# A change to a kernel

A Trainium2 kernel in raw Bass. Each change is traced through the code before it is run; then its result is given, and at the end why.

## The inputs

From the reference program:

~~~python
kernel_name = 'mk_rec_standalone_d1_rec_r8_160dc5'
~~~

The reference program's inputs, by name, type and shape:

~~~text
r_items: int32 [512, 50]
r_inputs: int32 [512, 50]
r_alias_inputs: int32 [512, 50]
L0_rec_item_features: float32 [12501, 128]
L0_rec_adj_row: int32 [150000]
L0_rec_adj_col: int32 [150000]
L0_rec_adj_val: float32 [150000]
L0_rec_emb: float32 [12501, 128]
L0_rec_w_1: float32 [256, 128]
L0_rec_w_2: float32 [128, 1]
L0_rec_glu1_w: float32 [128, 128]
L0_rec_glu1_b: float32 [128]
L0_rec_glu2_w: float32 [128, 128]
~~~

## The kernel

This version passes the check below. Parts that the changes do not touch are left out, as marked.

~~~python
from contextlib import ExitStack
import concourse.bass as bass
from concourse import mybir
ALU = mybir.AluOpType
ACT = mybir.ActivationFunctionType
AX_X = mybir.AxisListType.X
F32 = mybir.dt.float32
BF16 = mybir.dt.bfloat16
I32 = mybir.dt.int32
I16 = mybir.dt.int16
U8 = mybir.dt.uint8
P = 128
W_K = 12.0
EPS = 1e-12
LAYERS = 2
def ge(eng, sem, value):
    if isinstance(value, int) and value <= 0:
        return
    eng.wait_ge(sem, value)
def recommender_program(nc, items, inputs, alias, features, adj_row, adj_col, adj_val, emb,
                        w_1, w_2, glu1_w, glu1_b, glu2_w, out):
    B, L = items.shape
    N, D = emb.shape
    E = adj_row.shape[0]
    BT = B // P
    BUCKET = 256
    NB = -(-N // BUCKET)
    ROWS = NB * BUCKET
    COLS = E // P
    TAIL = E - COLS * P
    C = 8
    CA = 6
    SG = 8
    GR = -(-(COLS + 1) // (C * SG))
    R = 4
    NK = -(-(SG * C * P + NB * (R - 1)) // (R * P))
    LC = NK * R
    GC = SG * C
    H = GC // 2
    SKIP = NK // 2 + 1
    RANK = 19
    BIG = float(2 ** 23)
    KEPT = 7
    LAST = -(-(COLS + 1 - (GR - 1) * GC) // C)
    NKL = -(-(LAST * C * P + NB * (R - 1)) // (R * P)) // 2 * 2 + 1
    LCL = NKL * R
    SKIPL = NKL // 2 + 1
    FIRST = (LC - LCL) // (2 * R)
    Q = 4
    ECOLS = (GR * SG + Q) * C
# ... lines 51 to 54 left out
    T = 24
    GT = -(-(E + GR * NB * (R - 1)) // P)
    NT = -(-GT // T) * T
    GST = NT // T
    NU = GT + NB - 1
    NP = -(-NU // T) * T
    NST = NP // T
    FAR = float(2 ** 20)
    APART = 5
    assert N + FAR + N < 2 ** 24 and (ROWS + P) <= 2 * L * D and P * NP + P < 2 ** 22
    SR, PR, LEAD = 8, 6, 6
    LINE = 4 * D
    HALF, AT_ONCE = P // 2, 32
    NOWN = GST - 2
    M = 4
    NU = -(-NU // M) * M
    PER = NU // M
    RING = 4 * T
    BEHIND = RING - (NB - 1)
    GRP4 = 4
    NGRP = -(-GT // GRP4)
    KEEP = NOWN // 4
    RW = 2 * L * D + D
    LATE, LATE_END = 4, 2
    assert T % M == 0 and NP - T < NU <= NP and NT - T < GT <= NT - GRP4 and BEHIND > (LATE + 4) * GRP4 and NOWN == GST - 2
    def passes_of(c):
        return min(T, NU - T * c) if isinstance(c, int) else T
    OPEN, NORMS = 5, 8
    GRP = 7
# ... lines 84 to 86 left out
    LOOP = 2 * min(NST // 2 - 1, L // 2, NB // 2)
    LG = 4
    NG = -(-L // LG)
    NR = 4
    NS = -(-N // 512)
    REM = N - (NS - 1) * 512
    TURN = (NG + 1) // 2
    AT_A = -(-NS // (NG - TURN - 1))
    assert TURN < NG - 1 and AT_A * (NG - TURN - 1) >= NS
    PC = [NP // 3 * n for n in range(4)]
    HELD = "a column is held between 0 and N - 1, and an unused slot's is its tile's number, below NT <= N; a line has 512 bytes"
    FITS = "a tile's offset is 256 times the buckets that begin at or before it, less one: 0 to ROWS - 256"
    def is_own(j):
        return j % T == T - 1 and 1 <= j // T <= NOWN
    def landed_of(layer, gi):
        c, q = divmod(gi, T // GRP4)
        whole = [16 * sum(1 for k in range(GST) for j in range(T * k + GRP4 * q, min(T * k + GRP4 * q + GRP4, GT)) if not is_own(j))]
        return layer * whole[0] + 16 * sum(1 for k in range(c + 1) for j in range(T * k + GRP4 * q, min(T * k + GRP4 * q + GRP4, GT))
                                           if not is_own(j))
    assert T % 4 == 0 and NP % 3 == 0 and NP // 3 <= 512 and NP - P * (NP // P) > 0 and P + NB - 1 <= 2 * P
    HERE = "a pass's tile has its rows in one of RING slots: 0 to RING - 1, times D"
    with ExitStack() as ctx:
        def sb(name, shape, dt=F32):
            return ctx.enter_context(nc.sbuf_tensor(name, shape, dt))
        def sem(name):
            return ctx.enter_context(nc.semaphore(name))
        slots = nc.dram_tensor("sorted_edges", [NT * P // R, 2 * R], F32).ap()
        table1 = nc.dram_tensor("table1", [ROWS, D], F32).ap()
        combined = nc.dram_tensor("combined", [ROWS + P * APART, D], F32).ap()
# ... lines 116 to 119 left out
        at = [0]
        def carve(base, words, dt=F32):
            v = base[:, at[0]:at[0] + words]
            at[0] += words
            return v if dt == F32 else v.bitcast(dt)
# ... lines 125 to 146 left out
        blank = ring[:, at[0] - NK * P:at[0] - NK * P + 2 * NT].rearrange("p (x w) -> p x w", w=2)
        assert 2 * NT <= NK * P + GR * NB
        gofs = carve(ring, GR * NB).rearrange("p (g b) -> p g b", g=GR)
        delta = carve(ring, GR * (NB + 1)).rearrange("p (g b) -> p g b", g=GR)
        dstep = carve(ring, GR * (NB + 1)).rearrange("p (g b) -> p g b", g=GR)
# ... lines 152 to 186 left out
        seq = ring[:, 0:2 * L * D].rearrange("p (h l d) -> p h l d", h=2, l=L)
        stage = store[:, RW:RW + 4 * 512 * 2]
        ostage = stage[:, :].rearrange("p (s n) -> p s n", s=4)
        sqj = stage[:, 4 * D:6 * D].rearrange("p (q d) -> p q d", q=2)
        ident = sb("ident", [P, P])
        ones = sb("ones", [P, P])
        onesb = sb("onesb", [P, P], BF16)
        lower = sb("lower", [P, P], BF16)
        iota_r = sb("iota_r", [P, BUCKET])
        shared = sb("shared", [P, NB * (GC + GC // 2 + 2) // 2 + 1])
        at[0] = 0
        iota_bc = carve(shared, NB * GC // 2, BF16).rearrange("p (b t) -> p b t", t=GC)
        carry = carve(shared, NB * (GC // 2 + 2) // 2, BF16).rearrange("p (b t) -> p b t", t=GC // 2 + 2)
        at[0] = 0
        onehot = carve(shared, SR * BUCKET).rearrange("p (s r) -> p s r", r=BUCKET)
        low_i = shared[:, 0:-(-NT // P) * P].bitcast(I32).rearrange("p (m s) -> p m s", s=P)
        assert at[0] <= NB * (GC + GC // 2 + 2) // 2
        iota_l = sb("iota_l", [P, L])
        gate = sb("gate", [P, 3])
        toti = sb("toti", [P, NB], I32)
        toti2 = sb("toti2", [P, NB], I32)
        tot = sb("tot", [P, NB])
        ginv2 = sb("ginv2", [P, 2 * NB])
        plan = sb("plan", [P, 5, NB])
        bound = sb("bound", [P, 3, NB])
        bstep = sb("bstep", [P, 3, NB])
        coef = sb("coef", [P, 5])
        cum = sb("cum", [P, NB])
        start = sb("start", [P, NB])
        picked = sb("picked", [P, P])
        at[0] = 0
        counts = [carve(stage, GR * NB, dt).rearrange("p (g b) -> p g b", b=NB) for dt in (F32, I32, F32, F32)]
        gcnt, gpad_i, gpad, gcum = counts
        at[0] = 0
        lane = carve(stage, NB * GC // 2, I16).rearrange("p (b t) -> p b t", t=GC)
        summed = carve(stage, NB * (GC // 2 + 2) // 2, I16).rearrange("p (b t) -> p b t", t=GC // 2 + 2)
        block_at_l = carve(stage, NKL * P)
        assert at[0] <= 4 * 512 * 2
        block_id_l = sb("block_id_l", [P, NKL])
        lstart = sb("lstart", [P, GR, NB + 1])
        lscol = sb("lscol", [NB + 1, GR])
        dscol = sb("dscol", [NB + 1, GR])
        dsnow = sb("dsnow", [NB + 1, 1])
        block_id = sb("block_id", [P, NK])
        block_to = sb("block_to", [P, 2, NK], I32)
        iota_p = sb("iota_p", [P, P])
        moved = sb("moved", [P, 2, LC, 2])
        mlo = sb("mlo", [P, 2 * T])
# ... lines 235 to 278 left out
        bank = [ctx.enter_context(nc.psum_tensor(f"bank{i}", [P, 512], F32)) for i in range(8)]
        row_p = bank[0][:, 0:P]
        row_c = bank[1][:, 0:LC]
        def in_bank(bt, k, q):
            return bank[q + (2 * (k % 2) if bt == 0 else 0)]
        def two_steps(k):
            return [j for j in (2 * k, 2 * k + 1) if j < NG]
        def chunks(k):
            return range(AT_A * (k - TURN - 1), min(NS, AT_A * (k - TURN))) if k > TURN else range(0)
        def score_bank(bt, n):
            return bank[((5, 6) if bt < BT - 1 or n < 2 else ((5, 6), (0, 1), (2, 3))[n // 2 % 3])[n % 2]]
        def octv(b):
            return bank[b][:, 0:NB * C].rearrange("p (b t) -> p b t", t=C)
        def group_bank(g):
            return bank[4 + 2 * (g % 2)]
# ... lines 294 to 298 left out
        s_blank = sem("s_blank")
# ... lines 300 to 308 left out
        s_ls = sem("s_ls")
        s_lc = sem("s_lc")
        s_lcc = sem("s_lcc")
# ... lines 312 to 356 left out
        s_wTc = sem("s_wTc")
# ... lines 358 to 394 left out
        FULL, LEFT = N // BUCKET, N % BUCKET
# ... lines 396 to 400 left out
        kept = acc[:, 0:KEPT * NB * GC // 2].bitcast(BF16).rearrange("p (g b t) -> p g b t", g=KEPT, t=GC)
# ... lines 402 to 404 left out
        def _(sp):
            sp.wait_ge(s_init, 3)
            for n, (dst, src) in enumerate(((e_row, adj_row), (e_col, adj_col), (e_val, adj_val))):
                sp.dma_start(dst[:, 0:COLS], src[0:COLS * P].rearrange("(p t) -> p t", t=COLS)).then_inc(s_edge, 16)
                sp.dma_start(dst[0:TAIL, COLS:COLS + 1],
                             src[COLS * P:E].rearrange("(p t) -> p t", t=1)).then_inc(s_edge, 16)
            sp.wait_ge(s_blank, 2)
            sp.dma_start(slots.rearrange("(p x) w -> p (x w)", p=P), blank.rearrange("p x w -> p (x w)")).then_inc(s_zero, 16)
            sp.wait_ge(s_free, GR + 3)
            lines = slots.rearrange("(j x) w -> j (x w)", x=P // R)
# ... lines 415 to 425 left out
            def own_rows(source, first, h):
                for a in range(0, HALF, AT_ONCE):
                    _, starts = nc.values_load_multi_w_load_instructions(
                        own_at[2 * h:2 * h + 1, bass.ds(first + a, AT_ONCE)], engines=[mybir.EngineType.SP],
                        min_val=0, max_val=LINE * (N - 1), skip_runtime_bounds_check_because=HELD)
                    for p, begin in enumerate(starts):
                        sp.dma_start(msg_bytes[h][a + p:a + p + 1, :],
                                     source[bass.ds(begin, LINE)].rearrange("(o b) -> o b", o=1)).then_inc(s_line[h], 16)
            def own_tile(layer, source, r, h):
                if not (isinstance(r, int) and r < 4):
                    sp.wait_ge(s_mm[M - 1], r * (T // M) + (PER * layer - T // M))
                own_rows(source, (r - h) * (HALF // 4) - (0 if h else HALF), h)
            def own_tiles(layer, source):
                if layer:
                    sp.wait_ge(s_t1w, 16 * (NB // GRP))
                for r in range(1, 4):
                    own_tile(layer, source, r, r)
                with sp.Fori(1, KEEP) as i:
                    for h in range(4):
                        own_tile(layer, source, 4 * i + h, h)
                own_tile(layer, source, NOWN, 0)
            def table_rows(source, landed):
                sp.dma_start(big_rows[:, 0:FULL, :], source[0:FULL * BUCKET, :].rearrange("(b p q) d -> p b (q d)", p=P, q=2)
                             ).then_inc(landed, 16)
                sp.dma_start(big_rows[0:LEFT // 2, FULL, :],
                             source[FULL * BUCKET:N - 1, :].rearrange("(p q) d -> p (q d)", q=2)).then_inc(landed, 16)
                sp.dma_start(big_rows[LEFT // 2:LEFT // 2 + 1, FULL, 0:D], source[N - 1:N, :]).then_inc(landed, 16)
            sp.wait_ge(s_fz, 1)
# ... lines 454 to 469 left out
            sp.wait_ge(s_copy, 2)
            sp.dma_start(copies, ring[:, ROWS:ROWS + D].unsqueeze(1).broadcast_to([P, APART, D])).then_inc(s_cw, 16)
            for bt in range(BT):
                for q in range(-(-NS // 2)):
# ... lines 474 to 483 left out
        def _(pool):
            pool.iota(iota_bc[:, :, :], [[1, NB], [0, GC]], base=0, channel_multiplier=0,
                      allow_small_or_imprecise_dtypes=True).then_inc(s_cst, 1)
            pool.memset(onesb[:, :], 1.0).then_inc(s_cst, 1)
            pool.memset(ones[:, :], 1.0).then_inc(s_cst, 1)
            pool.memset(ident[:, :], 0.0).then_inc(s_cst, 1)
            pool.wait_ge(s_cst, 4)
            pool.affine_select(out=ident[:, :], in_=ident[:, :], compare_op=ALU.not_equal, fill=1.0, base=0,
                               pattern=[[-1, P]], channel_multiplier=1).then_inc(s_cst, 1)
            pool.affine_select(out=lower[:, :], in_=onesb[:, :], compare_op=ALU.is_gt, fill=0.0, base=0,
                               pattern=[[1, P]], channel_multiplier=-1).then_inc(s_cst, 1)
            pool.memset(gate[:, :], 0.0).then_inc(s_gate, 1)
            pool.iota(slot_iota[:, :], [[P, NP]], base=0, channel_multiplier=1,
                      allow_small_or_imprecise_dtypes=True).then_inc(s_cst, 1)
            pool.iota(iota_p[:, :], [[1, P]], base=0, channel_multiplier=0,
                      allow_small_or_imprecise_dtypes=True).then_inc(s_cst, 1)
            pool.iota(iota_c[:, :, :], [[1, LC], [0, C]], base=-(LC // 2), channel_multiplier=0,
                      allow_small_or_imprecise_dtypes=True).then_inc(s_cst, 1)
            pool.iota(block_at[:, :], [[R, NK], [LC, P]], base=-SKIP * R, channel_multiplier=0,
                      allow_small_or_imprecise_dtypes=True).then_inc(s_cst, 1)
            pool.iota(block_id[:, :], [[1, NK]], base=-SKIP, channel_multiplier=NK,
                      allow_small_or_imprecise_dtypes=True).then_inc(s_cst, 1)
            pool.iota(iota_r[:, :].rearrange("p (q n) -> p q n", q=2), [[1, 2], [2, P]], base=0, channel_multiplier=0,
                      allow_small_or_imprecise_dtypes=True).then_inc(s_cst, 1)
            pool.iota(iota_l[:, :], [[1, L]], base=0, channel_multiplier=0,
                      allow_small_or_imprecise_dtypes=True).then_inc(s_cst, 1)
            pool.iota(copy_at[:, :], [[0, 1]], base=ROWS, channel_multiplier=APART,
                      allow_small_or_imprecise_dtypes=True).then_inc(s_cst, 1)
            pool.wait_ge(s_cst, 12)
            pool.memset(block_id[0:1, 0:SKIP], FAR).then_inc(s_cst, 1)
            pool.iota(blank[:, :, 0:1], [[BUCKET, NT], [0, 1]], base=0, channel_multiplier=0,
                      allow_small_or_imprecise_dtypes=True).then_inc(s_blank, 1)
            pool.memset(blank[:, :, 1:2], 0.0).then_inc(s_blank, 1)
            def opened(n, waits):
                pool.wait_ge(s_gate, n + 1)
                for s, v in waits:
                    ge(pool, s, v)
                pool.tensor_tensor(gate[:, 0:1], gate[:, 1:2], gate[:, 1:2], ALU.add).then_inc(s_gate, 1)
            def scatter(g, h, blocks=NK, skip=0):
                opened(g, [(s_gev, g + 3), (s_to, g + 2)])
                for k in range(blocks):
                    pool.indirect_dma_start(slots, bass.IndirectOffsetOnAxis(block_to[:, h, k:k + 1], 0),
                                            moved[:, h, (skip + k) * R:(skip + k + 1) * R, :].rearrange("p r w -> p (r w)"), None,
                                            bounds_check=NT * P // R - 1, oob_is_err=False).then_inc(s_sct, 16)
                pool.wait_ge(s_free, g + 3)
                pool.wait_ge(s_sct, 16 * (NK * g + blocks))
                pool.tensor_tensor(gate[:, 2:3], gate[:, 1:2], gate[:, 1:2], ALU.add).then_inc(s_free, 1)
            pool.wait_ge(s_ls, 1)
            pool.iota(block_at_l[:, :], [[R, NKL], [LCL, P]], base=-SKIPL * R, channel_multiplier=0,
                      allow_small_or_imprecise_dtypes=True).then_inc(s_lat, 1)
            pool.iota(block_id_l[:, :], [[1, NKL]], base=-SKIPL, channel_multiplier=NKL,
                      allow_small_or_imprecise_dtypes=True).then_inc(s_lat, 1)
            pool.wait_ge(s_lat, 2)
            pool.memset(block_id_l[0:1, 0:SKIPL], FAR).then_inc(s_lat, 1)
# ... lines 538 to 543 left out
            def group_landed(layer, gi):
                c, q = divmod(gi, T // GRP4)
                pool.wait_ge(s_g[q], landed_of(layer, gi))
                if is_own(T * c + GRP4 * q + GRP4 - 1):
                    pool.wait_ge(s_line[c % 4], 16 * P)
                    pool.sem_clear(s_line[c % 4])
                pool.sem_inc(s_gd, 1)
            def known(gi):
                return max(0, gi + 1 - (LATE if gi < NGRP - LATE else LATE_END))
            def gather_group(layer, source, gi):
                for past in range(known(gi - 1), known(gi)):
                    group_landed(layer, past)
                if gi % 2 == 0 and GRP4 * gi >= RING:
                    pool.wait_ge(s_mm[M - 1], PER * layer + (GRP4 * gi + 2 * GRP4 - BEHIND) // M)
                for j in range(GRP4 * gi, min(GRP4 * gi + GRP4, GT)):
                    if is_own(j):
                        continue
                    pool.indirect_dma_start(msg[:, j % RING, :], None, source,
                                            bass.IndirectOffsetOnAxis(m_col[:, j:j + 1], 0)).then_inc(s_g[gi % (T // GRP4)], 16)
# ... lines 563 to 589 left out
        def _(act):
# ... lines 591 to 599 left out
            act.wait_ge(s_wT, 3)
            act.copy(g1T[:, :], bank[5][:, 0:D]).then_inc(s_wTc, 1)
            act.copy(g2T[:, :], bank[5][:, D:2 * D]).then_inc(s_wTc, 1)
            act.copy(eT[:, :], bank[5][:, 2 * D:2 * D + L]).then_inc(s_wTc, 1)
            act.wait_ge(s_pos, 1)
            act.copy(posb[:, :], bank[6][:, 0:L]).then_inc(s_posc, 1)
            act.wait_ge(s_cst, 15)
            act.copy(row_p, iota_p[:, :]).then_inc(s_row, 1)
            act.wait_ge(s_lcc, 1)
            act.activation(bank[6][:, 0:2 * LC], ones[:, 0:1].broadcast_to([P, 2 * LC]), ACT.Copy, scale=0.0).then_inc(s_az, 1)
            act.activation(bank[7][:, 0:NK], ones[:, 0:1].broadcast_to([P, NK]), ACT.Copy, scale=0.0).then_inc(s_az, 1)
            def evacuate(g, h):
                act.wait_ge(s_free, g + 2)
                act.copy(moved[:, h, :, :].rearrange("p c w -> p w c"),
                         group_bank(h)[:, 0:2 * LC].rearrange("p (w c) -> p w c", w=2)).then_inc(s_gev, 1)
# ... lines 615 to 635 left out
            def fetch(layer, c, h):
                ge(act, s_mm[M - 1], PER * layer + (T // M * (c - 1) if not isinstance(c, int) or c else -(passes_of(NST - 1) // M)))
                act.copy(mlo[:, h * T:(h + 1) * T], m_lo[:, bass.ds(c * T, T)])
                act.copy(mval[:, h * T:(h + 1) * T], m_val[:, bass.ds(c * T, T)]).then_inc(s_mr, 1)
            act.wait_ge(s_to, GR + 1)
            act.activation(acc[:, :], ones[:, 0:1].broadcast_to([P, ROWS]), ACT.Copy, scale=0.0).then_inc(s_az, 1)
            act.copy(bank[7][:, 0:BUCKET], iota_r[:, :]).then_inc(s_row, 1)
            for m in range(-(-NP // P)):
                w = min(P, NP - P * m)
# ... lines 645 to 653 left out
            def own_rows(source, first, h):
                for a in range(0, HALF, AT_ONCE):
                    _, starts = nc.values_load_multi_w_load_instructions(
                        own_at[2 * h + 1:2 * h + 2, bass.ds(first + a, AT_ONCE)], engines=[mybir.EngineType.Activation],
                        min_val=0, max_val=LINE * (N - 1), skip_runtime_bounds_check_because=HELD)
                    for p, begin in enumerate(starts):
                        act.dma_start(msg_bytes[h][HALF + a + p:HALF + a + p + 1, :],
                                      source[bass.ds(begin, LINE)].rearrange("(o b) -> o b", o=1)).then_inc(s_line[h], 16)
            def round_rows(layer, source, r, k):
                fetch(layer, r, k % 2)
                own_rows(source, (r - k) * (HALF // 4) - (0 if k else HALF), k)
            def layer_rounds(layer, source):
                own_rows(source, 0, 1)
                for r in range(2, 4):
                    round_rows(layer, source, r, r)
                with act.Fori(1, KEEP) as i:
                    for k in range(4):
                        round_rows(layer, source, 4 * i + k, k)
                round_rows(layer, source, NOWN, 0)
                for c in range(NOWN + 1, NST):
                    fetch(layer, c, c % 2)
# ... lines 675 to 698 left out
            def tanh_step(bt, k):
                m, w = NG * bt + k, min(LG, L - LG * k)
                act.wait_ge(s_z, m + 1)
                ge(act, s_y, NG * (bt - 1) + k + 1)
                for j in range(w):
                    l = LG * k + j
                    last = act.activation(nh1[:, l * P:(l + 1) * P], in_bank(bt, k, 1)[:, j * P:(j + 1) * P],
                                          ACT.Tanh, bias=posb[:, L - 1 - l:L - l])
                last.then_inc(s_th, 1)
            def read_in(bt, k):
                if bt >= BT:
                    return
                m, w = NG * bt + k, min(LG, L - LG * k)
                if k < NG:
                    act.wait_ge(s_x, m + 1)
                    ge(act, s_z, m - 1)
                    act.copy(xT[:, m % 2, 0:w * P], in_bank(bt, k, 0)[:, 0:w * P]).then_inc(s_xc, 1)
                if k:
                    tanh_step(bt, k - 1)
            for k in range(NG + 1):
                read_in(0, k)
            def gate_step(w, j):
                m, n = NG * w + j, min(LG, L - LG * j) * P
                act.wait_ge(s_ya, m + 1)
                ge(act, s_bt, m - 1)
                act.activation(nh2[:, m % 2, 0:n], ysum[:, m % 2, 0:n], ACT.Sigmoid).then_inc(s_sg, 1)
            def read_copy(bt, k):
                if bt < BT:
                    m, w = NG * bt + k, min(LG, L - LG * k)
                    act.wait_ge(s_x, m + 1)
                    ge(act, s_z, m - 1)
                    act.copy(xT[:, m % 2, 0:w * P], in_bank(bt, k, 0)[:, 0:w * P]).then_inc(s_xc, 1)
# ... lines 731 to 753 left out
        def _(dve):
# ... lines 755 to 761 left out
            def link(ins):
                chain[0] += 1
                ins.then_inc(s_v, 1)
                dve.wait_ge(s_v, chain[0])
            dve.wait_ge(s_edge, 96)
            dve.wait_ge(s_init, 4)
            link(dve.tensor_single_scalar(bkt_i, e_row, BUCKET.bit_length() - 1, ALU.arith_shift_right))
            link(dve.tensor_copy(bkt, bkt_i))
            dve.wait_ge(s_cst, 2)
            def hot_buckets(g):
                dve.tensor_tensor(hot_b[:, :, :], iota_bc[:, :, :],
                                  bkt[:, bass.ds(g * GC, GC)].unsqueeze(1).broadcast_to([P, NB, GC]),
                                  ALU.is_equal).then_inc(s_oh, 1)
            def count_group(g):
                dve.tensor_tensor(kept[:, g, :, :] if g < KEPT else tally[:, g % 2, :, :], iota_bc[:, :, :],
                                  bkt[:, g * GC:(g + 1) * GC].unsqueeze(1).broadcast_to([P, NB, GC]),
                                  ALU.is_equal).then_inc(s_oh1, 1)
            count_group(0)
            count_group(1)
            for g in range(GR):
                dve.wait_ge(s_h, g + 1)
                dve.tensor_reduce(gcnt[:, g, :], group_bank(g)[:, 0:NB * C].rearrange("p (b t) -> p b t", t=C),
                                  AX_X, ALU.add).then_inc(s_red, 1)
                if g + 2 < GR:
                    count_group(g + 2)
            dve.wait_ge(s_red, GR)
            dve.wait_ge(s_cst, 15)
            link(dve.tensor_scalar(gpad_i[:, :, :], gcnt[:, :, :], float(R - 1), None, ALU.add))
            link(dve.tensor_single_scalar(gpad_i[:, :, :], gpad_i[:, :, :], -R, ALU.bitwise_and))
            link(dve.tensor_copy(gpad[:, :, :], gpad_i[:, :, :]))
            for g in range(GR):
                last = dve.tensor_tensor_scan(gcum[:, g, :], ones[:, 0:NB], gpad[:, g, :], 0.0, ALU.mult, ALU.add)
            link(last)
            dve.tensor_copy(lstart[:, 0:GR, NB:NB + 1], gcum[:, :, NB - 1:NB])
            link(dve.tensor_tensor(lstart[:, 0:GR, 0:NB], gcum[:, :, :], gpad[:, :, :], ALU.subtract))
            link(dve.tensor_reduce(tot[:, :], gpad[:, :, :].rearrange("p g b -> p b g"), AX_X, ALU.add))
            link(dve.tensor_tensor_scan(cum[:, :], ones[:, 0:NB], tot[:, :], 0.0, ALU.mult, ALU.add))
            link(dve.tensor_tensor(start[:, :], cum[:, :], tot[:, :], ALU.subtract))
            dve.wait_ge(s_zero, 16)
            link(dve.tensor_copy(gofs[:, 0, :], start[:, :]))
            for g in range(1, GR):
                link(dve.tensor_tensor(gofs[:, g, :], gofs[:, g - 1, :], gpad[:, g - 1, :], ALU.add))
            dve.memset(delta[:, :, NB:NB + 1], FAR)
            link(dve.tensor_tensor(delta[:, :, 0:NB], gofs[:, :, :], lstart[:, 0:GR, 0:NB], ALU.subtract))
            link(dve.tensor_scalar(delta[:, :, :], delta[:, :, :], 1.0 / R, None, ALU.mult))
            dve.tensor_copy(dstep[:, :, 0:1], delta[:, :, 0:1])
            dve.tensor_tensor(dstep[:, :, 1:NB + 1], delta[:, :, 1:NB + 1], delta[:, :, 0:NB], ALU.subtract).then_inc(s_ls, 1)
            link(dve.tensor_single_scalar(bkt_i, e_row, BUCKET - 1, ALU.bitwise_and))
            link(dve.tensor_scalar(col_f, e_col, 0.0, float(N - 1), ALU.max, ALU.min))
            link(dve.scalar_tensor_tensor(code, col_f, float(BUCKET), bkt_i, ALU.mult, ALU.add))
            link(dve.scalar_tensor_tensor(code, bkt, 0.0, code, ALU.is_ge, ALU.mult))
            dve.wait_ge(s_lc, 1)
            dve.tensor_copy(lscol[:, :], bank[5][0:NB + 1, 0:GR])
            dve.tensor_copy(dscol[:, :], bank[5][0:NB + 1, GR:2 * GR]).then_inc(s_lcc, 1)
            def hot_columns(g, s, h):
                n, r = SG * g + s, s % Q
                dve.wait_ge(s_val, CA * n + CA)
                dve.tensor_tensor(hot_c[:, r, :, :], row_c.unsqueeze(2).broadcast_to([P, LC, C]),
                                  place_c[:, h, s * C:(s + 1) * C].unsqueeze(1).broadcast_to([P, LC, C]),
                                  ALU.is_equal).then_inc(s_hc, 1)
            def hot_partitions(g, s, h):
                n, r = SG * g + s, s % Q
                dve.wait_ge(s_pm, n + 1)
                dve.tensor_tensor(at_p[:, r, :, :], row_p.unsqueeze(1).broadcast_to([P, C, P]),
                                  place_p[:, h, s * C:(s + 1) * C].unsqueeze(2).broadcast_to([P, C, P]),
                                  ALU.is_equal).then_inc(s_hp, 1)
            def last_columns(g, s):
                n, r = SG * g + s, s % Q
                dve.wait_ge(s_hc, n + 1)
                dve.tensor_tensor(at_c[:, r, CA:C, :, :],
                                  hot_c[:, r, :, CA:C].rearrange("p n t -> p t n").unsqueeze(2).broadcast_to([P, C - CA, 2, LC]),
                                  pays[:, bass.ds(n * C + CA, C - CA), :].unsqueeze(3).broadcast_to([P, C - CA, 2, LC]),
                                  ALU.mult).then_inc(s_valv, 1)
            def edges_before(g):
                dve.wait_ge(s_pre, g + 1)
                dve.tensor_reduce(ahead[:, :], octv(5), AX_X, ALU.add).then_inc(s_rk, 1)
            def first_places(g):
                dve.wait_ge(s_rk, RANK * g + 1)
                dve.scalar_tensor_tensor(first[:, :], ahead[:, :], 1.0,
                                         lstart[:, bass.ds(g, 1), 0:NB].rearrange("p o b -> p (o b)"),
                                         ALU.add, ALU.add).then_inc(s_rk, 1)
            def first_rounded(g):
                dve.wait_ge(s_rk, RANK * g + 2)
                dve.tensor_scalar(round_1[:, :], first[:, :], 1.0 / P, BIG, ALU.mult, ALU.add).then_inc(s_rk, 1)
            def first_high(g):
                dve.wait_ge(s_rk, RANK * g + 3)
                dve.tensor_scalar(pairs[:, :, 0:1], round_1[:, :].unsqueeze(2), BIG, None, ALU.subtract).then_inc(s_rk, 1)
            def first_low(g):
                dve.wait_ge(s_rk, RANK * g + 4)
                dve.scalar_tensor_tensor(pairs[:, :, 1:2], pairs[:, :, 0:1], -float(P), first[:, :].unsqueeze(2),
                                         ALU.mult, ALU.add).then_inc(s_rk, 1)
            def pair_counts(g, hot):
                dve.tensor_tensor(pairs[:, :, 2:H + 2], hot[:, :, 0:H], hot[:, :, H:GC], ALU.add).then_inc(s_rk, 1)
            def lane_scan(g):
                dve.wait_ge(s_rk, RANK * g + 6)
                dve.tensor_tensor_scan(summed[:, :, :].rearrange("p b t -> p (b t)"),
                                       carry[:, :, :].rearrange("p b t -> p (b t)"),
                                       pairs[:, :, :].rearrange("p b t -> p (b t)"), 0.0, ALU.mult, ALU.add
                                       ).then_inc(s_rk, 1)
            def second_of_pair(g, hot):
                dve.wait_ge(s_rk, RANK * g + 7)
                dve.tensor_tensor(lane[:, :, H:GC], summed[:, :, 2:H + 2], hot[:, :, H:GC], ALU.mult).then_inc(s_rk, 1)
            def first_of_pair(g, hot):
                dve.tensor_tensor(lane[:, :, 0:H], summed[:, :, 2:H + 2], hot[:, :, H:GC], ALU.subtract).then_inc(s_rk, 1)
            def own_bucket(g, hot):
                dve.wait_ge(s_rk, RANK * g + 9)
                dve.tensor_tensor(lane[:, :, 0:H], lane[:, :, 0:H], hot[:, :, 0:H], ALU.mult).then_inc(s_rk, 1)
            def fold(g, step):
                rows = (49, 25, 13, 7, 4, 2, 1)
                half, skip = rows[step] // 2, rows[step + 1]
                dve.wait_ge(s_rk, RANK * g + 10 + step)
                if skip > 1:
                    last = dve.tensor_tensor(lane[:, 0:half, :], lane[:, 0:half, :],
                                             lane[:, skip:skip + half, :], ALU.add)
                else:
                    last = dve.tensor_tensor(posf[:, :], lane[:, 0, :], lane[:, 1, :], ALU.add)
                last.then_inc(s_rk, 1)
            def place_rounded(g, width):
                dve.wait_ge(s_rk, RANK * g + 16)
                dve.tensor_scalar(round_2[:, :], posf[:, :], (1.0 / width) * (1.0 + 2.0 ** -16), BIG, ALU.mult, ALU.add
                                  ).then_inc(s_rk, 1)
            def place_partition(g, h):
                dve.wait_ge(s_rk, RANK * g + 17)
                dve.tensor_scalar(place_p[:, h, :], round_2[:, :], BIG, None, ALU.subtract).then_inc(s_rk, 1)
            def place_column(g, h, width):
                dve.wait_ge(s_rk, RANK * g + 18)
                dve.scalar_tensor_tensor(place_c[:, h, :], place_p[:, h, :], -float(width), posf[:, :],
                                         ALU.mult, ALU.add).then_inc(s_rk, 1)
            def begun_buckets(g, grid, blocks):
                dve.tensor_copy(dsnow[:, :], dscol[:, bass.ds(g, 1)])
                dve.tensor_scalar(begun[0:NB + 1, 0:blocks * P], grid[0:NB + 1, :], lscol[:, bass.ds(g, 1)], None,
                                  ALU.is_ge).then_inc(s_bg, 1)
            def targets(g, h, number, blocks):
                dve.wait_ge(s_dst, g + 2)
                dve.wait_ge(s_free, g + 2)
                dve.tensor_tensor(block_to[:, h, 0:blocks], bank[7][:, 0:blocks], number[:, :], ALU.add).then_inc(s_to, 1)
            def sort_group(g, h, width=LC, hot=hot_b):
                for s in range(SG):
                    if s == 0 and hot is hot_b:
                        hot_buckets(g + 1)
                    elif s == 3:
                        edges_before(g + 1)
                    elif s == 4:
                        first_high(g + 1)
                    elif s == 5:
                        second_of_pair(g + 1, hot)
                        first_of_pair(g + 1, hot)
                        own_bucket(g + 1, hot)
                    elif s == 6:
                        fold(g + 1, 2)
                    elif s == 7:
                        fold(g + 1, 5)
                    if s == 0:
                        dve.wait_ge(s_rk, RANK * g + RANK)
                    hot_columns(g, s, h)
                    hot_partitions(g, s, h)
                    if s == 3:
                        first_places(g + 1)
                    elif s == 4:
                        first_low(g + 1)
                    elif s == 5:
                        fold(g + 1, 0)
                    elif s == 6:
                        fold(g + 1, 3)
                    elif s == 7:
                        place_rounded(g + 1, width)
                    last_columns(g, s)
                    if s == 1:
                        targets(g - 1, 1 - h, block_id, NK)
                    elif s == 2:
                        begun_buckets(g, block_at, NK)
                    elif s == 3:
                        first_rounded(g + 1)
                    elif s == 4:
                        pair_counts(g + 1, hot)
                        lane_scan(g + 1)
                    elif s == 5:
                        fold(g + 1, 1)
                    elif s == 6:
                        fold(g + 1, 4)
                    elif s == 7:
                        place_partition(g + 1, 1 - h)
                        place_column(g + 1, 1 - h, width)
            dve.wait_ge(s_lcc, 1)
            dve.tensor_copy(row_c, iota_c[:, :, 0]).then_inc(s_row, 1)
            dve.wait_ge(s_row, 2)
# ... lines 948 to 1034 left out
            def low_rows(a, b, w):
                rows = sorted_rows[0:w, a:b, :, 0]
                link(dve.tensor_copy(low_i[0:w, a:b, :], rows))
                link(dve.tensor_single_scalar(low_i[0:w, a:b, :], low_i[0:w, a:b, :], BUCKET - 1, ALU.bitwise_and))
                return dve.tensor_copy(rows, low_i[0:w, a:b, :])
            def code_columns(m):
                w = min(P, NT - P * m)
                dve.wait_ge(s_mtr, m + 1)
                return dve.tensor_copy(m_code[:, m * P:m * P + w], bank[m % 2][:, 0:w])
            def valid_weights(m):
                w = min(P, NP - P * m)
                dve.wait_ge(s_chk, m + 1)
                dve.tensor_tensor(m_val[:, m * P:m * P + w], bank[5 + m % 2][:, 0:w], m_val[:, m * P:m * P + w],
                                  ALU.mult).then_inc(s_pv, 1)
# ... lines 1049 to 1071 left out
            dve.wait_ge(s_mtc, 1)
            dve.tensor_single_scalar(m_col[:, 0:T], m_code[:, 0:T], BUCKET.bit_length() - 1, ALU.arith_shift_right).then_inc(s_mrdy, 1)
            low_rows(0, 1, P).then_inc(s_low, 1)
            for m in range(1, -(-NT // P)):
                code_columns(m).then_inc(s_mtc, 1)
            dve.wait_ge(s_mtc, -(-NT // P))
            dve.tensor_single_scalar(m_col[:, T:NT], m_code[:, T:NT], BUCKET.bit_length() - 1, ALU.arith_shift_right).then_inc(s_mrdy, 1)
            low_rows(1, NT // P, P).then_inc(s_low, 1)
            low_rows(NT // P, NT // P + 1, NT % P).then_inc(s_low, 1)
            for m in range(-(-NP // P)):
                valid_weights(m)
# ... lines 1083 to 1087 left out
            def one_hot(layer, it, u):
                if u % T == 0:
                    dve.wait_ge(s_mr, it * 2 + (NST * layer + u // T + 1))
                dve.tensor_scalar(onehot[:, u % SR, :], bank[7][:, 0:BUCKET], mlo[:, u:u + 1], mval[:, u:u + 1],
                                  ALU.is_equal, ALU.mult).then_inc(s_S[u % M], 1)
# ... lines 1093 to 1106 left out
            def session_rows(l, v):
                dve.wait_ge(s_v, v + l)
                for bt in range(BT):
                    last = dve.scalar_tensor_tensor(junkl[:, bt, :], iota_l[:, :], al_f[:, bt, bass.ds(l, 1)],
                                                    it_n[:, bt, :], ALU.is_equal, ALU.mult,
                                                    accum_out=sidf[:, bass.ds(l, 1), bt])
                last.then_inc(s_v, 1)
            def add_embeddings(c):
                dve.wait_ge(s_acc[M - 1], PER + T // M * (c + 1) + 1)
                dve.tensor_tensor(acc[:, bass.ds(2 * D * c, 2 * D)], acc[:, bass.ds(2 * D * c, 2 * D)],
                                  big[:, bass.ds(2 * D * c, 2 * D)], ALU.add).then_inc(s_ea, 1)
            def turns(layer, it, n):
                return it * (2 * T // M) + (PER * layer + n)
# ... lines 1120 to 1236 left out
            def mean_term(w, j):
                m, n = NG * w + j, min(LG, L - LG * j)
                dve.wait_ge(s_y, m + 1)
                ge(dve, s_sg, m - 1)
                dve.tensor_tensor(ysum[:, m % 2, 0:n * P].rearrange("p (l n) -> p l n", n=P),
                                  bank[2 + m % 2][:, 0:n * P].rearrange("p (l n) -> p l n", n=P),
                                  bias2[:, :].unsqueeze(1).broadcast_to([P, n, P]), ALU.add).then_inc(s_ya, 1)
            for w in range(BT):
                dve.wait_ge(s_hT, w + 1)
# ... lines 1246 to 1279 left out
        def _(pe):
            pe.wait_ge(s_wts, 112)
            pe.wait_ge(s_cst, 6)
            pe.transpose(bank[5][:, 0:D], g1[:, :], ident[:, :]).then_inc(s_wT, 1)
            pe.transpose(bank[5][:, D:2 * D], g2[:, :], ident[:, :]).then_inc(s_wT, 1)
            pe.transpose(bank[5][:, 2 * D:2 * D + L], erow[:, :], ident[0:L, 0:L]).then_inc(s_wT, 1)
            pe.wait_ge(s_wTc, 3)
            pe.matmul(bank[6][:, 0:L], w1a[:, :], eT[:, :], start=True, stop=True).then_inc(s_pos, 1)
            pe.wait_ge(s_posc, 1)
            for g in range(GR):
                pe.wait_ge(s_oh1, g + 1)
                for s in range(SG):
                    last = pe.matmul(group_bank(g)[:, 0:NB * C], onesb[:, :],
                                     (kept[:, g, :, :] if g < KEPT else tally[:, g % 2, :, :])[:, :, s * C:(s + 1) * C],
                                     start=(s == 0), stop=(s == SG - 1))
                last.then_inc(s_h, 1)
            pe.wait_ge(s_ls, 1)
            for g in range(GR):
                pe.matmul(bank[5][0:NB + 1, g:g + 1], lstart[0:1, g, :], ones[0:1, 0:1], start=True, stop=True)
                last = pe.matmul(bank[5][0:NB + 1, GR + g:GR + g + 1], dstep[0:1, g, :], ones[0:1, 0:1],
                                 start=True, stop=True)
            last.then_inc(s_lc, 1)
            pe.wait_ge(s_lcc, 1)
            def edges_before(g, hot):
                if hot is hot_b:
                    pe.wait_ge(s_oh, g - KEPT + 1)
                for s in range(SG):
                    last = pe.matmul(octv(5), lower[:, :], hot[:, :, s * C:(s + 1) * C],
                                     start=(s == 0), stop=(s == SG - 1))
                last.then_inc(s_pre, 1)
            def permute(g, s, h, steps):
                n, r = SG * g + s, s % Q
                if s == 0:
                    pe.wait_ge(s_gev, g + 1)
                pe.wait_ge(s_hp, n + 1)
                for t in range(C):
                    if t < CA:
                        pe.wait_ge(s_val, Q * CA + CA * n + t + 1)
                    elif t == CA:
                        pe.wait_ge(s_valv, n + 1)
                    last = pe.matmul(group_bank(h)[:, 0:2 * LC], at_p[:, r, t, :],
                                     at_c[:, r, t, :, :].rearrange("p w c -> p (w c)"),
                                     start=(s == 0 and t == 0), stop=(s == steps - 1 and t == C - 1))
                last.then_inc(s_pm, 1)
            def bucket_steps(g, blocks=NK):
                pe.wait_ge(s_bg, g + 1)
                for k in range(blocks):
                    last = pe.matmul(bank[7][:, k:k + 1], begun[0:NB + 1, k * P:(k + 1) * P], dsnow[:, :],
                                     start=True, stop=True)
                last.then_inc(s_dst, 1)
            pe.wait_ge(s_az, 2)
            pe.sem_inc(s_dst, 1)
            pe.sem_inc(s_gev, 1)
            pe.sem_inc(s_pm, Q)
            edges_before(0, kept[:, 0])
            def sort_group(g, h, hot):
                for s in range(SG):
                    permute(g, s, h, SG)
                    if s == 0:
                        edges_before(g + 1, hot)
                    elif s == 4:
                        bucket_steps(g)
            for g in range(KEPT - 1):
                sort_group(g, g % 2, kept[:, g + 1])
            with pe.Fori(KEPT // 2, GR // 2) as i:
                for h in range(2):
                    sort_group(2 * i + h, h, hot_b)
            for s in range(LAST):
                permute(GR - 1, s, 0, LAST)
                if s == 0:
# ... lines 1350 to 1352 left out
            for k in range(4):
                for n in range(3):
# ... lines 1355 to 1357 left out
                    if k < 3:
                        ins = pe.matmul(bank[(n, (3, 5, 6)[n])[k % 2]][:, 0:b - a], coef[0:NB, k:k + 1].broadcast_to([NB, P]),
                                        tile_ge[:, a:b], start=True, stop=True)
                    else:
                        ins = pe.matmul(bank[(3, 5, 6)[n]][0:1, 0:b - a], ones[0:NB, 0:1], tile_ge[:, a:b], start=True, stop=True)
                    ins.then_inc(s_map, 1)
            def turned(m):
                w = min(P, NT - P * m)
                ge(pe, s_mtc, m - 1)
                pe.transpose(bank[m % 2][:, 0:w], sorted_rows[0:w, m, :, 0], ident[0:w, 0:w]).then_inc(s_mtr, 1)
            def pass_chunk(m):
                w = min(P, NP - P * m)
                h = min(P, NT - P * m)
                ge(pe, s_mta, m - 1)
                ge(pe, s_pv, m - 1)
                for q in range(2):
                    last = pe.matmul(bank[2 + m % 2 + 3 * q][:, 0:w], sorted_rows[0:h, m, :, q], pick[0:h, m, 0:w],
                                     start=True, stop=(m == 0))
                    if m:
                        last = pe.matmul(bank[2 + m % 2 + 3 * q][:, 0:w], sorted_rows[:, m - 1, :, q], pick[:, m - 1, P:P + w],
                                         start=False, stop=True)
                last.then_inc(s_chk, 1)
# ... lines 1380 to 1419 left out
            pe.matmul(bank[4][:, 3 * P:3 * P + D], ident[:, row:row + 1].broadcast_to([P, P]),
                      ring[:, 2 * D * FULL + side * D:2 * D * FULL + (side + 1) * D], start=True, stop=True).then_inc(s_copy, 1)
            for g in range(NB):
                pe.wait_ge(s_gn, g + 1)
# ... lines 1424 to 1427 left out
            def first_product(bt, k):
                m, w = NG * bt + k, min(LG, L - LG * k)
                pe.wait_ge(s_xc, m + 1)
                ge(pe, s_th, m if bt else m - 1)
                pe.matmul(in_bank(bt, k, 1)[:, 0:w * P], w1b[:, :], xT[:, m % 2, 0:w * P], start=True, stop=True).then_inc(s_z, 1)
            def rows_in(bt, k):
                if bt >= BT:
                    return
                m, w = NG * bt + k, min(LG, L - LG * k)
                pe.wait_ge(s_sq[bt % 2 * NG + k], 16 * w * (bt // 2 + 1))
                ge(pe, s_xc, m if bt else m - 1)
                for j in range(w):
                    last = pe.transpose(in_bank(bt, k, 0)[:, j * P:(j + 1) * P], seq[:, bt % 2, LG * k + j, :], ident[:, :])
                last.then_inc(s_x, 1)
            def read_out(bt, k):
                m, w = NG * bt + k, min(LG, L - LG * k)
                pe.wait_ge(s_sg, m + 1)
                ge(pe, s_bm, m - 1)
                for j in range(w):
                    last = pe.matmul(bank[(4, 7)[m % 2]][:, j:j + 1], nh2[:, m % 2, j * P:(j + 1) * P], w2c[:, :],
                                     start=True, stop=True)
                last.then_inc(s_bt, 1)
            def scores(bt, n):
                w = 512 if n < NS - 1 else REM
                since = n // 2 if bt < BT - 1 else max(0, n // 2 - 2)
                if n % 2:
                    ge(pe, s_scv, (NS // 2) * bt + since)
                else:
                    ge(pe, s_sca, (-(-NS // 2)) * bt + since)
                pe.matmul(score_bank(bt, n)[:, 0:w], selT[:, :], acc[:, 512 * n:512 * n + w],
                          start=True, stop=True).then_inc(s_sc, 1)
            def inner_product(w, j):
                m, n = NG * w + j, min(LG, L - LG * j) * P
                if j == 0 and w == 0:
                    pe.wait_ge(s_th, NG)
                pe.wait_ge(s_th, m + 1)
                ge(pe, s_ya, m - 1)
                pe.matmul(bank[2 + m % 2][:, 0:n], g1T[:, :], nh1[:, j * LG * P:j * LG * P + n],
                          start=True, stop=True).then_inc(s_y, 1)
            for k in range(NG):
                rows_in(0, k)
# ... lines 1469 to 1471 left out
            for w in range(BT):
# ... lines 1473 to 1475 left out
                pe.wait_ge(s_hsc, w + 1)
                pe.matmul(bank[7][:, P:2 * P], g2T[:, :], hsT[:, :], start=True, stop=True).then_inc(s_p2, 1)
                for k in range(NG):
                    steps = two_steps(k)
# ... lines 1480 to 1502 left out
_INS = ["r_items", "r_inputs", "r_alias_inputs", "L0_rec_item_features", "L0_rec_adj_row", "L0_rec_adj_col",
        "L0_rec_adj_val", "L0_rec_emb", "L0_rec_w_1", "L0_rec_w_2", "L0_rec_glu1_w", "L0_rec_glu1_b", "L0_rec_glu2_w"]
def kernel(**inputs):
# ... lines 1506 to 1511 left out
    for name in _INS:
        a = _np.ascontiguousarray(inputs[name])
        arrays[f"in_{name}"] = a
        args.append(nc.dram_tensor(f"in_{name}", a.shape, _mybir.dt.from_np(a.dtype), kind="ExternalInput").ap())
    shape = (inputs["r_items"].shape[0], inputs["L0_rec_emb"].shape[0])
    args.append(nc.dram_tensor("scores", shape, _mybir.dt.float32, kind="ExternalOutput").ap())
# ... lines 1518 to 1521 left out
~~~

## The check

Each version is built for the chip and then run in the instruction-level simulator with its race detector on. The run must end, and the outputs must be finite and agree with the reference within bounds. A version can fail by a data race, a semaphore race, a deadlock, NaN or inf, wrong values, a read of memory that it has not written, or a refusal by the build. The simulator fills memory that was never written with NaN and refuses most reads of bytes that still belong to an earlier tile. The race detector takes semaphore waits and drains, with what follows from them, as order. Queue order serves between TensorE's matmuls and transposes, except in the row-tile case below; on another engine it does not order a compute instruction's write after an earlier compute instruction's read, whatever the distance. It also counts as data races, when nothing orders them, two engines on one PSUM bank and 32-partition quadrant, reads included; two matmuls from different row tiles of one tiling mode into one bank and quadrant; and two Pool instructions in which different Q7 cores both read or both write the same 16 partitions, the cores being counted from each operand's start partition. A wait on an engine's compute instruction covers its earlier compute instructions. Most reads of SBUF or PSUM bytes last written under another tensor's name are refused, padding included.

## Change 1, to the kernel above

~~~diff
--- before.py
+++ after.py
@@ -216,7 +216,9 @@
         picked = sb("picked", [P, P])
         at[0] = 0
         counts = [carve(stage, GR * NB, dt).rearrange("p (g b) -> p g b", b=NB) for dt in (F32, I32, F32, F32)]
-        gcnt, gpad_i, gpad, gcum = counts
+        gcnt, gpad_i, _, gcum = counts
+        gsum, gpad_flat = (stage[:, GR * NB * n:GR * NB * (n + 1)] for n in (1, 2))
+        gpad = gpad_flat.rearrange("p (b g) -> p g b", g=GR)
         at[0] = 0
         lane = carve(stage, NB * GC // 2, I16).rearrange("p (b t) -> p b t", t=GC)
         summed = carve(stage, NB * (GC // 2 + 2) // 2, I16).rearrange("p (b t) -> p b t", t=GC // 2 + 2)
@@ -511,8 +513,9 @@
                       allow_small_or_imprecise_dtypes=True).then_inc(s_cst, 1)
             pool.wait_ge(s_cst, 12)
             pool.memset(block_id[0:1, 0:SKIP], FAR).then_inc(s_cst, 1)
-            pool.iota(blank[:, :, 0:1], [[BUCKET, NT], [0, 1]], base=0, channel_multiplier=0,
+            pool.iota(blank[:, :, :], [[BUCKET, NT], [0, 2]], base=0, channel_multiplier=0,
                       allow_small_or_imprecise_dtypes=True).then_inc(s_blank, 1)
+            pool.wait_ge(s_blank, 1)
             pool.memset(blank[:, :, 1:2], 0.0).then_inc(s_blank, 1)
             def opened(n, waits):
                 pool.wait_ge(s_gate, n + 1)
@@ -794,13 +797,9 @@
             link(last)
             dve.tensor_copy(lstart[:, 0:GR, NB:NB + 1], gcum[:, :, NB - 1:NB])
             link(dve.tensor_tensor(lstart[:, 0:GR, 0:NB], gcum[:, :, :], gpad[:, :, :], ALU.subtract))
-            link(dve.tensor_reduce(tot[:, :], gpad[:, :, :].rearrange("p g b -> p b g"), AX_X, ALU.add))
-            link(dve.tensor_tensor_scan(cum[:, :], ones[:, 0:NB], tot[:, :], 0.0, ALU.mult, ALU.add))
-            link(dve.tensor_tensor(start[:, :], cum[:, :], tot[:, :], ALU.subtract))
             dve.wait_ge(s_zero, 16)
-            link(dve.tensor_copy(gofs[:, 0, :], start[:, :]))
-            for g in range(1, GR):
-                link(dve.tensor_tensor(gofs[:, g, :], gofs[:, g - 1, :], gpad[:, g - 1, :], ALU.add))
+            link(dve.tensor_tensor_scan(gsum, ones[:, 0:1].broadcast_to([P, NB * GR]), gpad_flat, 0.0, ALU.mult, ALU.add))
+            link(dve.tensor_tensor(gofs[:, :, :], gsum.rearrange("p (b g) -> p g b", g=GR), gpad[:, :, :], ALU.subtract))
             dve.memset(delta[:, :, NB:NB + 1], FAR)
             link(dve.tensor_tensor(delta[:, :, 0:NB], gofs[:, :, :], lstart[:, 0:GR, 0:NB], ALU.subtract))
             link(dve.tensor_scalar(delta[:, :, :], delta[:, :, :], 1.0 / R, None, ALU.mult))
@@ -811,8 +810,10 @@
             link(dve.scalar_tensor_tensor(code, col_f, float(BUCKET), bkt_i, ALU.mult, ALU.add))
             link(dve.scalar_tensor_tensor(code, bkt, 0.0, code, ALU.is_ge, ALU.mult))
             dve.wait_ge(s_lc, 1)
-            dve.tensor_copy(lscol[:, :], bank[5][0:NB + 1, 0:GR])
-            dve.tensor_copy(dscol[:, :], bank[5][0:NB + 1, GR:2 * GR]).then_inc(s_lcc, 1)
+            dve.tensor_copy(lscol[:, :], bank[2][0:NB + 1, 0:GR])
+            dve.tensor_copy(dscol[:, :], bank[2][0:NB + 1, GR:2 * GR]).then_inc(s_lcc, 1)
+            link(dve.tensor_copy(start[:, :], gofs[:, 0, :]))
+            dve.tensor_tensor(tot[:, :], cum[:, :], start[:, :], ALU.subtract)
             def hot_columns(g, s, h):
                 n, r = SG * g + s, s % Q
                 dve.wait_ge(s_val, CA * n + CA)
@@ -1293,13 +1294,7 @@
                                      (kept[:, g, :, :] if g < KEPT else tally[:, g % 2, :, :])[:, :, s * C:(s + 1) * C],
                                      start=(s == 0), stop=(s == SG - 1))
                 last.then_inc(s_h, 1)
-            pe.wait_ge(s_ls, 1)
-            for g in range(GR):
-                pe.matmul(bank[5][0:NB + 1, g:g + 1], lstart[0:1, g, :], ones[0:1, 0:1], start=True, stop=True)
-                last = pe.matmul(bank[5][0:NB + 1, GR + g:GR + g + 1], dstep[0:1, g, :], ones[0:1, 0:1],
-                                 start=True, stop=True)
-            last.then_inc(s_lc, 1)
-            pe.wait_ge(s_lcc, 1)
+            pe.wait_ge(s_wTc, 3)
             def edges_before(g, hot):
                 if hot is hot_b:
                     pe.wait_ge(s_oh, g - KEPT + 1)
@@ -1307,6 +1302,14 @@
                     last = pe.matmul(octv(5), lower[:, :], hot[:, :, s * C:(s + 1) * C],
                                      start=(s == 0), stop=(s == SG - 1))
                 last.then_inc(s_pre, 1)
+            edges_before(0, kept[:, 0])
+            pe.wait_ge(s_ls, 1)
+            for g in range(GR):
+                pe.matmul(bank[2][0:NB + 1, g:g + 1], lstart[0:1, g, :], ones[0:1, 0:1], start=True, stop=True)
+                last = pe.matmul(bank[2][0:NB + 1, GR + g:GR + g + 1], dstep[0:1, g, :], ones[0:1, 0:1],
+                                 start=True, stop=True)
+            last.then_inc(s_lc, 1)
+            pe.wait_ge(s_lcc, 1)
             def permute(g, s, h, steps):
                 n, r = SG * g + s, s % Q
                 if s == 0:
@@ -1331,7 +1334,6 @@
             pe.sem_inc(s_dst, 1)
             pe.sem_inc(s_gev, 1)
             pe.sem_inc(s_pm, Q)
-            edges_before(0, kept[:, 0])
             def sort_group(g, h, hot):
                 for s in range(SG):
                     permute(g, s, h, SG)
~~~

### Trace

1. The hunks, in the diff's order.
 - Allocation: `gpad` becomes a bucket-major view of `gpad_flat`, part 2 of `stage`; `gsum` is part 1, which `gpad_i` also occupies.
 - Pool: the iota now covers both words of `blank`, then `pool.wait_ge(s_blank, 1)` precedes the memset of word 1.
 - DVE offsets: the reduce into `tot`, the scan into `cum`, the subtract into `start` and the chain of `gofs` adds go. One scan into `gsum` and one subtract into `gofs` come in.
 - DVE after `s_lc`: `lscol` and `dscol` come from bank 2 instead of bank 5. `start` is copied from `gofs[:, 0, :]`, and `tot` is `cum` less `start`.
 - PE: a wait on `s_wTc` is added, `edges_before(0, ...)` moves ahead of the column matmuls, those move to bank 2, and the old call goes.

2. Layout of `stage`. `carve` hands out four runs of GR*NB words at offsets 0, 1, 2 and 3 times GR*NB. The new slices for n = 1 and 2 are exactly the second and third runs, so `gcum` at run 3 is not touched. Does `gsum` overwrite `gpad_i` too early? `gpad_i` is last read by `link(dve.tensor_copy(gpad[:, :, :], gpad_i[:, :, :]))`, and `link` makes DVE wait for that completion. Both views are under the name `stage`. That closes the overwrite.

3. Index order of `gpad`. With "p (b g) -> p g b", element (g, b) lies at word b*GR + g. The copy from `gpad_i` writes through the view, so each value lands at its own word. `gcum[:, g, :]` scans `gpad[:, g, :]` with a step of GR, which still runs over buckets for a fixed g. `lstart` is unchanged in value.

4. The new scan. Over `gpad_flat` the order is (b 0, g 0), (b 0, g 1), up to (b 0, g GR-1), then (b 1, g 0). At (b, g) `gsum` holds everything of earlier buckets plus groups 0 to g of bucket b. Subtracting `gpad` leaves the former offset: g = 0 gives start[b], a middle g gives start[b] plus the earlier groups, and the last g gives the offset of the last group. `ones[:, 0:1].broadcast_to` is a stride-0 read of a [P, P] buffer, with NB*GR elements on all three sides. Both instructions are linked, so the values are complete when `delta` reads them. The sums are whole numbers below the 2^22 bound that the kernel asserts for its passes, so the fp32 scan is exact.

5. `gofs` and the `blank` DMA. `gofs` can overlap the tail of `blank`, by the assertion `2 * NT <= NK * P + GR * NB`. The first write to `gofs` must follow the DMA read of `blank`. `dve.wait_ge(s_zero, 16)` stands before the scan and hence before that write, so the full DMA increment closes it.

6. The Pool hunk. The iota pattern is [BUCKET, NT] and [0, 2], matching the 2*NT words of `blank`. Both instructions write word 1 of each pair, and the Trainium skill's GPSIMD page does not treat consecutive Pool instructions as a barrier between cores. The added `pool.wait_ge(s_blank, 1)` can only be met by the iota, because the memset's increment comes after it. SP still waits for 2. The result is BUCKET*x and 0, as before.

7. PE and bank 5. `edges_before(0, kept[:, 0])` reads `lower` and `kept[:, 0]`. PE waited for `s_cst` at 6 and for `s_oh1` at 1 in the count loop. Can ACT still be reading bank 5 from the weight transposes? `pe.wait_ge(s_wTc, 3)` covers the three copies. DVE no longer reads columns out of bank 5, and its later reduce of `octv(5)` waits for `s_pre` at g + 1 = 1. The group-0 counts are in bank 4 and bank 6, so they do not meet bank 5.

8. PE and bank 2. The matmuls write partitions 0 to NB, columns g and GR + g, and their rows come from `lstart` and `dstep`, which `s_ls` announces after the DVE links. DVE reads bank 2 only after `s_lc`, and PE goes on only after `s_lcc`. The printed lines put no other user on bank 2 at this stage; the left-out lines cannot be judged. ACT's zeroing of banks 6 and 7 still waits for `s_lcc`, which now comes after `edges_before(0)` in PE order, so no cycle arises: DVE's wait on `s_lc` needs only PE, and PE needs only `s_ls` from DVE.

9. The copy of `start`. `link(dve.tensor_copy(start[:, :], gofs[:, 0, :]))` reads `gofs`, whose writer was linked in step 4. `start` is complete before the next instruction. Pool's `block_at_l` goes into `stage`, not into `gofs`, and follows `s_ls`, which comes after the last reads of `gpad` and `gsum`. Closed.

10. The inputs of `tot`. The line is `dve.tensor_tensor(tot[:, :], cum[:, :], start[:, :], ALU.subtract)`. `start` is settled. Who writes `cum`? It is its own tensor, `cum = sb("cum", [P, NB])`, not a view of `stage`. The sole printed writer was `link(dve.tensor_tensor_scan(cum[:, :], ones[:, 0:NB], tot[:, :], ...))`, which the diff deletes.

11. Could another new line fill it? The running sums up to the last group of bucket b are in `gsum` at word b*GR + GR - 1, and would be the right value for `cum[b]`. No added line copies them there: the scan writes `gsum`, the subtract writes `gofs`, and the copies write `lscol`, `dscol` and `start`. The diff is complete for changed lines. A left-out unchanged line would have had to write `cum` before this point, and in the former code such a write would only have been overwritten by the scan. Any write in the later left-out block comes after this read on DVE's own queue.

12. So on every schedule, DVE reads NB words of `cum` on all 128 partitions before anything has written them. The memory holds the NaN fill. How the left-out planning lines use `tot`, `cum` and `start` is not printed, but the read itself is already the fault.

13. Weighing. The layouts, the scan, the Pool wait, the bank moves and the semaphore counts all close. The certain fault is the unwritten `cum`, met right after the `s_lcc` copies and independent of timing. The forecast is a refusal for a read of memory that was never written; a report of NaN is the nearest other form of the same fault.

Verdict before the run: it reads memory that it has not written, or goes out of bounds (chance of passing: 6 in 100).

### Result

The version read memory that it had not written, or went out of bounds.

~~~text
RuntimeError: Attempt to read data for sbuf tensor cum (id: 25) accessed memory that's uninitialized
~~~

## Trying a fix

Steps 10 to 12 found this: the message's `cum` (id 25) is the `[P, NB]` tensor whose scan the change deleted while `tot` still reads it. The repair copies group GR - 1 of `gsum` into `cum` before `s_ls` lets Pool write over `stage`.

~~~diff
--- before.py
+++ after.py
@@ -800,4 +800,5 @@
             dve.wait_ge(s_zero, 16)
             link(dve.tensor_tensor_scan(gsum, ones[:, 0:1].broadcast_to([P, NB * GR]), gpad_flat, 0.0, ALU.mult, ALU.add))
+            dve.tensor_copy(cum[:, :], gsum.rearrange("p (b g) -> p g b", g=GR)[:, GR - 1, :])
             link(dve.tensor_tensor(gofs[:, :, :], gsum.rearrange("p (b g) -> p g b", g=GR), gpad[:, :, :], ALU.subtract))
             dve.memset(delta[:, :, NB:NB + 1], FAR)
~~~

The linked scan completes `gsum` before the copy, and the following linked subtract covers the copy before `tot` reads `cum`. Its values equal the deleted scan's. The copy adds no semaphore count or space and precedes `s_ls`, so Pool's `block_at_l` cannot race with it. The wait for `s_row` at 2 likely covers the unlinked `tot`. Remaining risk lies in left-out users of bank 2, or of `gofs` before its late copy; a pass is likely. Chance of passing: 88 in 100.

The patched version passed the check.

The pass confirms that the copy from `gsum` cures the fault in `cum`; the patched version was not run on a chip. It adds one DVE instruction, no wait, and keeps every part of the change. The cause's "while `tot` still reads it" is false: the former `tot` was reduced from `gpad`, and the change added its read of `cum`. What the try said of other users of bank 2 and `gofs` rested on left-out lines; the wait for `s_row` at 2 is printed, and the readers of `tot` are not.

## Why change 1 failed

The rule is the check's: memory must be written before it is read. Before the change, `tot` came from `gpad`, the linked scan wrote `cum` from `tot`, and only then did `start` read `cum`, so writer and reader stood in order.

A chip would be harmed too: `cum` would hold whatever the SBUF bytes held, and `tot` would be computed from that. The lines that use `tot` afterwards are left out.

The trace in hindsight. The forecast was right, and steps 10 to 12 decided it. Step 7 is false in "The group-0 counts are in bank 4 and bank 6": `group_bank(g)` is `bank[4 + 2 * (g % 2)]`, so group 0 uses only bank 4 and group 1 bank 6. The conclusion there, no meeting with bank 5, stands. Step 2 is loose in "Both views are under the name `stage`": `stage = store[:, RW:RW + 4 * 512 * 2]` makes it a slice of `store`. Both views still share one tensor, so its conclusion stands. Step 8 leaned on left-out lines for other users of bank 2, and step 11 on reasoning about an unseen writer. The failing run settles the doubt about `cum`; the patched version's pass settles, for the check, that the layouts, the Pool wait and the move to bank 2 work together, though no run tested one of them alone.

To carry over. When a change replaces a chain of computations by a shorter one, take each tensor whose writer is deleted and look for every remaining or added reader, then name the new line that writes it first.
